# A change to a kernel

A Trainium2 kernel in raw Bass. Each change is traced through the code before it is run; then its result is given, and at the end why.

## The inputs

From the reference program:

~~~python
kernel_name = 'mk_adj_resnorm_d4_adj_r2_ce3f48'
~~~

The reference program's inputs, by name, type and shape:

~~~text
x: float32 [5120, 64]
adj: float32 [5120, 5120]
L0_gnn_W_u: float32 [64, 64]
L0_gnn_diag_u: float32 [2048]
L0_gnn_par_u: float32 [2]
L0_gnn_W_i: float32 [64, 64]
L0_gnn_diag_i: float32 [3072]
L0_gnn_par_i: float32 [2]
L0_gnn_ln_gamma: float32 [64]
L0_gnn_ln_beta: float32 [64]
L2_gnn_W: float32 [128, 64]
L2_gnn_b: float32 [64]
L3_gnn_weight: float32 [4, 64, 64]
L3_gnn_bias: float32 [64]
~~~

## The kernel

This version passes the check below. Parts that the changes do not touch are left out, as marked.

~~~python
from contextlib import ExitStack
import concourse.bass as bass
from concourse import mybir
F32 = mybir.dt.float32
ALU = mybir.AluOpType
ACT = mybir.ActivationFunctionType
AX = mybir.AxisListType
P = 128
LN_EPS = 1e-5
L2_EPS = 1e-12
def build(nc, x, adj, w_u, diag_u, par_u, w_i, diag_i, par_i, gamma, beta, l2_w, l2_b, l3_w, l3_b, out):
    N, F = x.shape
    BLK = 512
    NB = N // BLK
    TB = BLK // P
    NT = N // P
    UB = diag_u.shape[0] // BLK
    UT = UB * TB
    SWEEPS = 6
    HEAD = (0, 2, 3, 2, 2, 2)
    SLOW_ENDS = (1, 2)
    QUICK_ENDS = (3, 4)
    LATE_HEAD, SWAPPED = 2, 1
    SOON_BEGUN, SOON_H = 3, {(1, 1): 7, (2, 2): 8}
    FAR_UNTIL = (15, 3)
    REACH = 12
    HOLD, HELD = (3, 5), 3
    HT = TB // 2
    RING, NAT, NAT_FAR = 12, 6, 2
    IN_QUARTERS = 3
    SLOTS, BASE_SLOT, FAR_SLOT = 16, 16, 17
    BLOCKS = NB * NB
    COLUMN = NB // 2
    BEHIND, BEHIND_LAST, COLUMNS_PER_STEP = 10, 6, 2
    assert NB % 2 == 0 and RING >= NB + 2 and RING + NAT - NAT_FAR == SLOTS
    at_dram = nc.dram_tensor("a_transposed", [NB, NB, P, TB * BLK], F32, kind="Internal").ap()
    a_blocks = adj.rearrange("(t p) j -> p t j", p=P)
    x_rows = x.rearrange("(t p) f -> p t f", p=P)
    out_rows = out.rearrange("(t p) f -> p t f", p=P)
    ctx = ExitStack()
    with ctx:
        def sb(name, shape, dt=F32):
            return ctx.enter_context(nc.sbuf_tensor(name, shape, dt))
        def pb(name):
            return ctx.enter_context(nc.psum_tensor(name, [P, BLK], F32))
        def two_banks(name):
            return ctx.enter_context(nc.psum_tensor(name, [P, 2 * BLK], F32))
        def sem(name):
            return ctx.enter_context(nc.semaphore(name))
        blk = sb("blk", [P, SLOTS, TB, BLK])
        rows = sb("rows", [P, NT, F])
        part = sb("part", [P, N])
        row_part = sb("row_part", [P, NT, NB])
        inv_deg = sb("inv_deg", [P, NT])
        u_rows = sb("u_rows", [P, TB, F])
        u_turned = sb("u_turned", [P, BLK])
        ta, tb_, tc, centred = (sb(f"temp{k}", [P, TB, F]) for k in range(4))
        out_rows_centred = [centred, tb_]
        stats = sb("stats", [P, TB, nc.vector.BN_STATS_DIM])
        mean_var = sb("mean_var", [P, TB, nc.vector.BN_AGGR_DIM])
        row_sum = sb("row_sum", [P, TB])
        power_in = sb("power_in", [P, TB])
        power_out = sb("power_out", [P, TB])
        ident = sb("ident", [P, P])
        w0 = sb("w0", [P, 2, 2, F])
        first_copy = sb("first_copy", [P, 1])
        x_close = sb("x_close", [P, TB, F])
        u_last = x_close
        turn2 = sb("turn2", [P, 2, F])
        turn3 = sb("turn3", [P, 3, F])
        w3_copy = sb("w3_copy", [P, F])
        diag_flat = sb("diag_flat", [NT, P])
        diag = sb("diag", [P, NT])
        par = sb("par", [P, 2, 2])
        par_prod = sb("par_prod", [P, 2])
        vec = sb("vec", [P, 4, F])
        minus_half = sb("minus_half", [P, TB])
        with nc.sbuf_tensor("nat_far", [P, NAT_FAR, TB, BLK], F32) as nat_far, \
                nc.sbuf_tensor("e", [P, NT, F], F32) as e_rows:
            pass
        vectors = sb("vectors", [P, NT, 2, F])
        with nc.sbuf_tensor("early_blk", [P, TB, BLK], F32) as early_blk:
            pass
        base = sb("base", [P, NT, F])
        ps_pair = [two_banks(f"ps_turn{k}") for k in range(2)]
        ps_t = [ps_pair[k // 2][:, k % 2 * BLK:(k % 2 + 1) * BLK] for k in range(TB)]
        ps_u = [pb(f"ps_u{k}") for k in range(2)]
        ps_h = [pb(f"ps_h{k}") for k in range(2)]
        back_halves = [ps[:, :].rearrange("p (t h f) -> p t f h", t=TB, h=2) for ps in ps_u]
        ps_both = ps_u
        ps_last_h = ps_h + [ps_u[1], ps_t[3]]
        ps_own = ps_h + [ps_t[2], ps_u[0], ps_t[3]]
        yw = [[ps_t[n][:, :].rearrange("p (t k f) -> p t k f", t=TB, k=2)[:, :, k, :] for k in range(2)]
              for n in range(2)]
        yw_wide = [ps_t[n][:, :].rearrange("p (t g) -> p t g", t=TB) for n in range(2)]
        yw_three = [ps_pair[n][:, :].rearrange("p (t g) -> p t g", t=TB) for n in range(2)]
        y_halves = [ps_t[n][:, :].rearrange("p (t h f) -> p t f h", t=TB, h=2) for n in range(2)]
        ps_xt = ps_t[3]
        x_in_turned = [u_turned[:, 0:HT * P], part[:, 0:HT * P]]
        diag_in = ps_u[1][:, BLK - NT:BLK]
        xw_in = [ps[:, HT * P:TB * P] for ps in ps_h]
        consts_loaded = sem("consts_loaded")
        par_u_loaded = sem("par_u_loaded")
# ... lines 104 to 110 left out
        x_closed = sem("x_closed")
        xt_ready = sem("xt_ready")
        xt_copied = sem("xt_copied")
        xw_ready = sem("xw_ready")
        xw_used = sem("xw_used")
        e_ready = sem("e_ready")
        nat_loaded = [sem(f"nat_loaded{k}") for k in range(NAT)]
        quarter_loaded = [[sem(f"quarter_loaded{n}_{c}") for c in range(TB - 1)] for n in range(IN_QUARTERS)]
        nat_summed = sem("nat_summed")
        u_added = sem("u_added")
        u_copied = sem("u_copied")
        u_back = sem("u_back")
        u_ready = sem("u_ready")
        turned = sem("turned")
        at_evacuated = sem("at_evacuated")
        at_stored = [sem(f"at_stored{k}") for k in range(RING)]
        multiplied = sem("multiplied")
        h_added = sem("h_added")
        last_h_done = sem("last_h_done")
        hy_ready = sem("hy_ready")
        raw_loaded = [sem(f"raw_loaded{k}") for k in range(FAR_SLOT + NAT_FAR)]
        block_done = sem("block_done")
        own_copied = sem("own_copied")
        kept = sem("kept")
        own_added = sem("own_added")
        last_added = sem("last_added")
        y_added = sem("y_added")
        y_back = sem("y_back")
        y_used = sem("y_used")
        var_ready = sem("var_ready")
        pow_ready = sem("pow_ready")
# ... lines 142 to 147 left out
        N_CONSTS, N_WEIGHTS = 4, 12
        N_ROOTS = 6 * NB
        MERGED = (1, 2)
        def at(s, r):
            return NB - 1 - r if s % 2 == 0 else r
        BOTH, END, BEGIN, LAST = range(4)
        SPLIT = 4
        blocks = []
        after, mid, ahead = {}, {}, {}
        def then(what, s, r, where=None):
            after.setdefault(len(blocks), []).append((what, s, r))
            if where is not None:
                where.setdefault(len(blocks), []).append((what, s, r))
        for s in range(SWEEPS):
# ... lines 162 to 176 left out
                def diagonal(rows):
                    for r in rows:
                        blocks.append((s, r, r, BEGIN))
                        then("keep", s, r)
                def column(c):
                    diagonal([c])
                    if c == 0 and s == SOON_BEGUN:
                        for r in range(1, head + 1):
                            then("turn", s, r, ahead)
                    blocks.extend((s, r, c, BEGIN) for r in range(c + 1, head + 1))
                    if s == LATE_HEAD and c + 2 <= head:
                        then("turn", s, c + 2, ahead)
# ... lines 189 to 256 left out
        for s in MERGED:
            first = HEAD[s] + 2
            for r in range(NB):
# ... lines 260 to 270 left out
                after.setdefault(b, []).append(("copy_x", s, r))
        group = [(("both", "both", "own", "last")[which], s, r) for s, r, q, which in blocks]
        def own_bank(s, r):
            if s == 0:
                return 3 - r % 2
            if s in MERGED and r <= HEAD[s]:
                return (0, 1, 2, 4)[r]
            return r % 2
        def opens(b):
            return group[b] not in group[:b]
        def closes(b):
            return group[b] not in group[b + 1:]
        in_both = [(s, r) for s in range(1, SWEEPS - 1) for r in range(HEAD[s] + 1, NB)]
        def n_kept(s, r):
            return sum(k <= (s, r) for k in in_both)
        copied = [(s, r) for s in range(SWEEPS - 1) for r in range(NB) if s not in MERGED or (s, r) not in in_both]
        added = [(s, r) for s in range(SWEEPS - 1) for r in range(NB) if s in MERGED or (s, r) in in_both]
        diagonals = [(s, r) for s, r, q, which in blocks if r == q and which == BEGIN]
        def n_copied(s, r):
            return sum(k in copied for k in diagonals[:diagonals.index((s, r)) + 1])
        def n_added(s, r):
            return sum(k in added for k in diagonals[:diagonals.index((s, r)) + 1])
# ... lines 293 to 297 left out
        def nat_slot(n):
            return RING + n % NAT if n % NAT < NAT - NAT_FAR else None
        def nat(n):
            return nat_far[:, n % NAT - (NAT - NAT_FAR)] if nat_slot(n) is None else blk[:, nat_slot(n)]
        left_turned = {n % RING: n for n in range(BLOCKS - RING, BLOCKS)}
        left_nat = {FAR_SLOT + n % NAT - (NAT - NAT_FAR) if nat_slot(n) is None else nat_slot(n): n
                    for n in range(BLOCKS - NAT, BLOCKS)}
        spans, span_of = [[(i, NB - 1), []] for i in range(NB)], []
        for b, (s, r, q, which) in enumerate(blocks):
            key = at(s, r), at(s, q)
            found = [n for n in range(len(spans)) if spans[n][0] == key
                     and (n < NB and not spans[n][1]
                          or spans[n][1] and (b - spans[n][1][-1] <= REACH or s in HOLD and q < r <= HELD))]
            if found:
                spans[found[-1]][1].append(b)
                span_of.append(found[-1])
            else:
                span_of.append(len(spans))
                spans.append([key, [b]])
        slot_of = [(BLOCKS - NB + i) % RING for i in range(NB)]
        last_use = [0] * (FAR_SLOT + NAT_FAR)
        last_use[BASE_SLOT] = -BLOCKS
        first_base = turn_at[3, 0]
        for slot in (*range(SLOTS), *range(FAR_SLOT, FAR_SLOT + NAT_FAR)):
            if slot in left_nat:
                last_use[slot] = left_nat[slot] - (2 + max(0, slot - FAR_SLOT)) * BLOCKS
            elif left_turned[slot] < BLOCKS - NB:
                last_use[slot] = left_turned[slot] - BLOCKS
            else:
                last_use[slot] = spans[left_turned[slot] % NB][1][-1]
# ... lines 328 to 331 left out
        for key, its in spans[NB:]:
            slot = min((n for n in range(len(last_use)) if its[-1] < free_until[n]), key=lambda n: last_use[n])
            assert last_use[slot] < its[0]
            slot_of.append(slot)
            loads.append((key, slot, last_use[slot]))
            load_no.append(sum(1 for l in loads if l[1] == slot))
            last_use[slot] = its[-1]
        def raw(slot):
            if slot >= FAR_SLOT:
                return nat_far[:, slot - FAR_SLOT]
            return early_blk[:, :, :] if slot == BASE_SLOT else blk[:, slot]
        def half(k):
            return slice(k % 2 * F, (k % 2 + 1) * F)
        def y_parts(s, r):
            return slice(0, P) if s == SWEEPS - 1 or r <= HEAD[s] else half(s - 1)
        def n_behind(n):
            return max(0, n + 1 - max(BEHIND_LAST, BEHIND - n // (COLUMNS_PER_STEP * NB)))
        @block.sync
        def _(sp):
            def store(n):
                j, i = divmod(n, NB)
                sp.wait_ge(at_evacuated, TB * (n + 1))
                sp.dma_start(at_dram[i, j], blk[:, n % RING].rearrange("p t n -> p (t n)"))\
                    .then_inc(at_stored[n % RING], 16)
            for n in range(BLOCKS):
                j, i = divmod(n, NB)
                if n >= NAT:
                    sp.wait_ge(turned, TB * (n - NAT + 1))
                    sp.wait_ge(u_added, n - NAT + 1)
                    sp.wait_ge(nat_summed, n - NAT + 1)
                if n < NB:
                    tiles = slice(n * TB, (n + 1) * TB)
                    sp.dma_start(rows[:, tiles, :], x_rows[:, tiles, :]).then_inc(x_loaded[n], 16)
                if n < IN_QUARTERS:
                    for c in range(TB):
                        sp.dma_start(nat(n)[:, c, :], a_blocks[:, n * TB + c, 0:BLK])\
                            .then_inc(quarter_loaded[n][c] if c < TB - 1 else nat_loaded[n], 16)
                else:
                    sp.dma_start(nat(n), a_blocks[:, i * TB:(i + 1) * TB, j * BLK:(j + 1) * BLK])\
                        .then_inc(nat_loaded[n % NAT], 16)
                for k in range(n_behind(n - 1), n_behind(n)):
                    store(k)
            n_there = [0] * RING
            def wait_stored(n):
                if n_there[n % RING] < n // RING + 1:
                    n_there[n % RING] = n // RING + 1
                    sp.wait_ge(at_stored[n % RING], 16 * n_there[n % RING])
            def load(n):
                (i, j), slot, b = loads[n]
                wait_stored(NB * j + i)
                if slot < RING:
                    wait_stored(left_turned[slot])
                if b >= 0:
                    sp.wait_ge(block_done, b + 1)
                elif slot == BASE_SLOT:
                    sp.wait_ge(u_added, BLOCKS)
                elif slot < RING:
                    sp.wait_ge(multiplied, left_turned[slot] + 1)
                else:
                    sp.wait_ge(turned, TB * (left_nat[slot] + 1))
                    sp.wait_ge(u_added, left_nat[slot] + 1)
                    sp.wait_ge(nat_summed, left_nat[slot] + 1)
                sp.dma_start(raw(slot).rearrange("p t n -> p (t n)"), at_dram[i, j])\
                    .then_inc(raw_loaded[slot], 16)
            begun = []
            for k in range(n_behind(BLOCKS - 1), BLOCKS):
                store(k)
                for n, (key, slot, b) in enumerate(loads):
# ... lines 400 to 402 left out
            for n in range(len(loads)):
                if n not in begun:
                    load(n)
            for r in range(NB):
                if r < NB - 1:
                    sp.wait_ge(out_scaled, r + 1)
                else:
                    sp.wait_ge(out_ready, 1)
                i = at(SWEEPS - 1, r)
                sp.dma_start(out_rows[:, i * TB:(i + 1) * TB, :], rows[:, i * TB:(i + 1) * TB, :])\
                    .then_inc(stored, 16)
            sp.wait_ge(stored, 16 * NB)
        @block.gpsimd
        def _(pool):
            nc.gpsimd.memset(ident[:, :], 0.0).then_inc(ident_ready, 1)
            pool.wait_ge(ident_ready, 1)
            nc.gpsimd.affine_select(out=ident[:, :], in_=ident[:, :], compare_op=ALU.not_equal, fill=1.0,
                                    base=0, pattern=[[-1, P]], channel_multiplier=1).then_inc(ident_ready, 1)
            with pool.Fori(0, N_ROOTS) as n:
                pool.wait_ge(var_ready, n + 1)
                nc.gpsimd.tensor_tensor(power_out[:, :], power_in[:, :], minus_half[:, :], ALU.pow)\
                    .then_inc(pow_ready, 1)
        @block.scalar
        def _(act):
            def const(dst, src, loaded=consts_loaded):
                act.dma_start(dst, src).then_inc(loaded, 16)
# ... lines 429 to 431 left out
            for h in range(2):
                const(w0[half(h), 0, h, :], w_u)
            const(par[:, 1, :], par_i.partition_broadcast(P), par_i_loaded)
            act.wait_ge(ident_ready, 2)
            nc.scalar.activation(first_copy[:, :], ident[:, 0:1], ACT.Copy)
            def load_rows_of_l0():
                for k, v in enumerate((gamma, beta, l2_b, l3_b)):
                    const(vec[:, k, :], v.partition_broadcast(P), weights_loaded)
            def load_turn_weights():
                y2, x2 = half(1), half(0)
                const(turn2[y2, 0, :], l2_w[F:2 * F, :], weights_loaded)
                const(turn2[x2, 0, :], l2_w[F:2 * F, :], weights_loaded)
                const(turn2[x2, 1, :], l2_w[0:F, :], weights_loaded)
                y3, x3 = half(2), half(3)
                const(turn3[y3, 0, :], l3_w[3], weights_loaded)
                const(turn3[x3, 0, :], l3_w[2], weights_loaded)
                const(turn3[x3, 1, :], l3_w[1], weights_loaded)
                const(turn3[x3, 2, :], l3_w[0], weights_loaded)
                const(w3_copy[x3, :], l3_w[3], weights_loaded)
            for n in range(BLOCKS):
                if n >= RING:
                    act.wait_ge(multiplied, n - RING + 1)
                    act.wait_ge(at_stored[n % RING], 16 * (n // RING))
                for t in range(TB):
                    act.wait_ge(turned, TB * n + t + 1)
                    nc.scalar.activation(blk[:, n % RING, t, :], ps_t[t][:, :], ACT.Copy)\
                        .then_inc(at_evacuated, 1)
                if n == 0:
                    for h in range(2):
                        const(w0[half(h), 1, h, :], w_i, w_i_loaded)
                if n == NB + 1:
                    load_rows_of_l0()
                if n == NB + 5:
                    load_turn_weights()
            def keep_own(b, s, r):
                act.wait_ge(block_done, b)
                act.wait_ge(y_back, NB * s + r + 1)
                i = at(s, r)
                parts = half(s) if s in MERGED else half(s - 1) if (s, r) in in_both else slice(0, P)
                nc.scalar.activation(part[parts, i * BLK:(i + 1) * BLK], ps_own[own_bank(s, r)][parts, :],
                                     ACT.Copy).then_inc(own_copied, 1)
            def scale_out(r):
                i = at(SWEEPS - 1, r)
                act.wait_ge(out_centred, r + 1)
                act.wait_ge(pow_ready, N_ROOTS - NB + r + 1)
                for t in range(TB):
                    mm = nc.scalar.activation(rows[:, i * TB + t, :], out_rows_centred[r % 2][:, t, :], ACT.Copy,
                                              scale=power_out[:, t:t + 1])
                mm.then_inc(out_scaled, 1)
            for b in sorted(after):
                for what, s, r in after[b]:
# ... lines 483 to 486 left out
                    if what == "copy_x":
# ... lines 488 to 491 left out
                        act.wait_ge(xt_ready, NB * s + r + 1)
                        x_in_part = part[half(s + 1), i * BLK:(i + 1) * BLK].rearrange("f (u k p) -> f k u p", k=2, p=P)
                        for k in range(2):
                            mm = nc.scalar.activation(x_in_part[:, k],
                                                      ps_xt[half(k), 0:HT * P].rearrange("f (u p) -> f u p", u=HT),
                                                      ACT.Copy)
                        mm.then_inc(xt_copied, 1)
        @block.tensor
        def _(pe):
            pe.wait_ge(ident_ready, 2)
            def turn_diag():
                pe.wait_ge(consts_loaded, 16 * N_CONSTS)
                pe.matmul(diag_in, diag_flat[:, :], ident[0:NT, 0:NT], start=True, stop=True)\
                    .then_inc(diag_turned, 1)
            def turn_x_in(i):
                pe.wait_ge(x_loaded[i], 16)
                if i > 1:
                    pe.wait_ge(xw_used, i - 1)
                for u in range(HT):
                    mm = pe.transpose(ps_h[i % 2][:, u * P:(u + 1) * P],
                                      rows[:, i * TB + 2 * u:i * TB + 2 * u + 2, :].rearrange("p t f -> p (t f)"),
                                      ident[:, :])
                mm.then_inc(xt_ready, 1)
            def times_w(i):
                pe.wait_ge(xt_copied, i + 1)
                if i == 0:
                    pe.wait_ge(w0_cleared, 1)
                pe.wait_ge(w_i_loaded if i >= UB else consts_loaded, 32 if i >= UB else 16 * N_CONSTS)
                for u in range(HT):
                    mm = pe.matmul(xw_in[i % 2][:, u * P:(u + 1) * P], x_in_turned[i % 2][:, u * P:(u + 1) * P],
                                   w0[:, int(i >= UB)].rearrange("p k f -> p (k f)"), start=True, stop=True)
                mm.then_inc(xw_ready, 1)
            def turn_block(n):
                pe.wait_ge(nat_loaded[n % NAT], 16 * (n // NAT + 1))
                for t in range(TB):
                    if n > 0:
                        pe.wait_ge(at_evacuated, TB * (n - 1) + t + 1)
                    for c in range(TB):
                        mm = pe.transpose(ps_t[t][:, c * P:(c + 1) * P], nat(n)[:, c, t * P:(t + 1) * P],
                                          ident[:, :])
                    mm.then_inc(turned, 1)
            def turn_quarters(n, between={}):
                for c in range(TB):
                    if c < TB - 1:
                        pe.wait_ge(quarter_loaded[n][c], 16)
                    else:
                        pe.wait_ge(nat_loaded[n], 16)
                    for t in range(TB):
                        if c == 0 and n > 0:
                            pe.wait_ge(at_evacuated, TB * (n - 1) + t + 1)
                        mm = pe.transpose(ps_t[t][:, c * P:(c + 1) * P], nat(n)[:, c, t * P:(t + 1) * P], ident[:, :])
                        if c == TB - 1:
                            mm.then_inc(turned, 1)
                    if c in between:
                        between[c]()
            def u_part(n):
                j, i = divmod(n, NB)
                pe.wait_ge(nat_loaded[n % NAT], 16 * (n // NAT + 1))
                if j == 0:
                    pe.wait_ge(e_ready, i + 1)
                elif j > 1 and i == 0:
                    pe.wait_ge(u_ready, j - 1)
                for c in range(TB):
                    mm = pe.matmul(ps_u[j % 2][half(c), :], e_rows[:, i * TB + c, :], nat(n)[:, c, :],
                                   start=i == 0 and c < 2, stop=i == NB - 1 and c >= TB - 2)
                mm.then_inc(u_added, 1)
            def u_turn_back(j):
                pe.wait_ge(u_copied, j + 1)
                for t in range(TB):
                    mm = pe.transpose(ps_u[j % 2][:, t * P:(t + 1) * P], u_turned[:, t * P:(t + 1) * P], ident[:, :])
                mm.then_inc(u_back, 1)
            def h_part(n):
                pe.wait_ge(u_ready, n // NB + 1)
                pe.wait_ge(at_evacuated, TB * (n + 1))
                if n > 1:
                    pe.wait_ge(h_added, n - 1)
                for t in range(TB):
                    mm = pe.matmul(ps_h[n % 2][half(t), :], u_rows[:, t, :], blk[:, n % RING, t, :],
                                   start=t < 2, stop=t >= TB - 2)
                mm.then_inc(multiplied, 1)
            for k in range(16):
                pe.transpose(ps_h[1][:, k % TB * P:(k % TB + 1) * P], ident[:, :], ident[:, :])
            def first_e():
                turn_diag()
                times_w(0)
            def first_u():
                u_part(0)
                times_w(1)
            turn_x_in(0)
            turn_quarters(0, {1: first_e})
            turn_x_in(1)
            turn_quarters(1, {0: first_u})
            for n in range(1, NB):
                if n + 1 < NB:
                    turn_x_in(n + 1)
                u_part(n)
                if n + 1 < NB:
                    times_w(n + 1)
                if n + 1 < IN_QUARTERS:
                    turn_quarters(n + 1)
                else:
                    turn_block(n + 1)
            for p in range(COLUMN, BLOCKS // 2):
                u_part(2 * p)
                u_part(2 * p + 1)
                if p % COLUMN == 0:
                    u_turn_back(p // COLUMN - 1)
                if p > COLUMN:
                    turn_block(2 * p)
                turn_block(2 * p + 1)
                if p == BLOCKS // 2 - 1:
                    u_turn_back(NB - 1)
                h_part(2 * p - NB)
                h_part(2 * p + 1 - NB)
            pe.wait_ge(u_ready, NB)
            TURN = {2: turn2[:, :, :].rearrange("p k f -> p (k f)"), 3: turn3[:, :, :].rearrange("p k f -> p (k f)")}
            def turn(s, r):
                i, n = at(s, r), NB * s + r
                if r > 0:
                    pe.wait_ge(y_added, (NB - 1) * (s - 1) + r)
                    if r == NB - 1 and s in SLOW_ENDS:
                        pe.wait_ge(last_added, SLOW_ENDS.index(s) + 1)
                else:
                    pe.wait_ge(own_copied, n_copied(s - 1, NB - 1))
                    if n_added(s - 1, NB - 1) > 0:
                        pe.wait_ge(own_added, n_added(s - 1, NB - 1))
                    if s - 1 in MERGED:
                        pe.wait_ge(xt_copied, NB * s)
                pe.wait_ge(y_used, n if s == 3 and r == 0 else n - 1)
                if s not in TURN:
                    for t in range(TB):
                        mm = pe.transpose(ps_t[n % 2][:, t * P:(t + 1) * P],
                                          part[:, i * BLK + t * P:i * BLK + (t + 1) * P], ident[:, :])
                    mm.then_inc(y_back, 1)
                    return
                dst = yw_three[n % 2][:, :, 0:3 * F] if s == 3 else yw_wide[n % 2]
                for t in range(TB):
                    mm = pe.matmul(dst[:, t, :], part[:, i * BLK + t * P:i * BLK + (t + 1) * P],
                                   TURN[s], start=True, stop=True)
                mm.then_inc(y_back, 1)
            def turn_x(s, r):
                m = NB * (s - MERGED[0]) + r
# ... lines 634 to 641 left out
                for u in range(HT):
                    mm = pe.transpose(ps_xt[:, u * P:(u + 1) * P],
                                      x_close[:, 2 * u:2 * u + 2, :].rearrange("p t f -> p (t f)"), ident[:, :])
                mm.then_inc(xt_ready, 1)
            DO = {"turn": turn, "turn_x": turn_x}
            def multiply_block(b):
# ... lines 648 to 657 left out
                if start and group[b][0] == "own":
                    before = own_before[s, r]
                    if before is not None:
                        pe.wait_ge(own_copied, n_copied(*before))
                        if n_added(*before) > 0:
# ... lines 663 to 680 left out
                for t in range(TB):
# ... lines 682 to 684 left out
                    vs = vectors[:, at(s, q) * TB + t]
                    first, last = start and t == 0, stop and t == TB - 1
                    if which == BOTH:
                        left, acc = vs.rearrange("p h f -> p (h f)"), bank[:, :]
                    else:
                        k = s if which == BEGIN else s - 1
                        left = vs[:, k % 2, :]
                        acc = bank[half(t), :]
                        first, last = start and t < 2, stop and t >= TB - 2
                    mm = pe.matmul(acc, left, tiles[:, t, :], start=first, stop=last)
                mm.then_inc(block_done, 1)
            def last_h_part(e, half_way=None):
                if e < 2:
                    pe.wait_ge(h_added, BLOCKS - NB + e - 1)
                elif e >= len(ps_last_h):
                    pe.wait_ge(hy_ready, e - len(ps_last_h) + 1)
                for t in range(TB):
                    if t == HT and half_way is not None:
                        half_way()
                    mm = pe.matmul(ps_last_h[e % len(ps_last_h)][half(t), :], u_last[:, t, :],
                                   blk[:, (BLOCKS - 1 - e) % RING, t, :],
                                   start=t < 2, stop=t >= TB - 2)
                mm.then_inc(last_h_done, 1)
            row_0 = [[b for b in range(len(blocks)) if blocks[b][0] == 0 and blocks[b][1] == r]
                     for r in range(NB - 2)]
            pe.wait_ge(at_evacuated, TB * BLOCKS)
            def turn_h(e):
                i = NB - 1 - e
                pe.wait_ge(hy_ready, e + 1)
                if e > 1:
                    pe.wait_ge(y_used, e - 1)
                for t in range(TB):
                    mm = pe.transpose(ps_t[e % 2][:, t * P:(t + 1) * P],
                                      part[:, i * BLK + t * P:i * BLK + (t + 1) * P], ident[:, :])
                mm.then_inc(y_back, 1)
            last_h_part(0)
            last_h_part(1, lambda: turn_h(0))
            for e in range(NB):
                if e > 0:
                    turn_h(e)
                for k in range(2 if e == 0 else e + 4, min(e + 5, NB)):
                    if k not in SOON_H.values():
                        last_h_part(k)
                for b in row_0[e - 1] if 1 <= e <= NB - 2 else ():
# ... lines 729 to 736 left out
        def _(dve):
            V = nc.vector
            V.memset(w0[half(0), :, 1, :], 0.0)
            V.memset(w0[half(1), :, 0, :], 0.0)
            dve.drain().then_inc(w0_cleared, 1)
            V.memset(minus_half[:, :], -0.5)
            V.memset(turn2[half(1), 1, :], 0.0)
            V.memset(turn3[half(2), 1:3, :], 0.0)
            def by_pairs(t):
                return t[:, :, :].rearrange("p (t k) f -> p k t f", k=2)
            def copy_x_in(i):
                dve.wait_ge(xt_ready, i + 1)
                if i > 1:
                    dve.wait_ge(xw_ready, i - 1)
                V.tensor_copy(x_in_turned[i % 2], ps_h[i % 2][:, 0:HT * P]).then_inc(xt_copied, 1)
            def make_e(i):
                tiles = slice(i * TB, (i + 1) * TB)
                dve.wait_ge(xw_ready, i + 1)
                V.tensor_tensor(ta[:, :, :], xw_in[i % 2].rearrange("p (t f) -> p t f", t=TB),
                                diag[:, tiles].unsqueeze(2).broadcast_to([P, TB, F]), ALU.mult)
                dve.drain().then_inc(xw_used, 1)
                V.tensor_tensor(e_rows[:, tiles, :], rows[:, tiles, :], ta[:, :, :], ALU.add).then_inc(e_ready, 1)
                dve.drain()
            def add_h(n):
                cols = slice(n % NB * BLK, (n % NB + 1) * BLK)
                dve.wait_ge(multiplied, n + 1)
                if n < NB:
                    V.tensor_copy(part[:, cols], ps_h[n % 2][:, :]).then_inc(h_added, 1)
                else:
                    V.tensor_tensor(part[:, cols], part[:, cols], ps_h[n % 2][:, :], ALU.add)\
                        .then_inc(h_added, 1)
            def copy_u(j):
                dve.wait_ge(u_added, NB * (j + 1))
                V.tensor_copy(u_turned[:, :], ps_u[j % 2][:, :]).then_inc(u_copied, 1)
            def copy_u_rows(j):
                dve.wait_ge(u_back, j + 1)
                V.reduce_sum((u_rows if j < NB - 1 else u_last)[:, :, :], back_halves[j % 2], AX.X).then_inc(u_ready, 1)
            def sum_rows(n):
                j, i = divmod(n, NB)
                dve.wait_ge(nat_loaded[n % NAT], 16 * (n // NAT + 1))
                V.reduce_sum(row_part[:, i * TB:(i + 1) * TB, j], nat(n), AX.X).then_inc(nat_summed, 1)
            def double_x(i):
                dve.wait_ge(weights_loaded, 16 * N_WEIGHTS)
                x_i = rows[:, i * TB:(i + 1) * TB, :]
                V.scalar_tensor_tensor(out=x_i, in0=x_i, scalar=2.0,
                                       in1=vec[:, 1, :].unsqueeze(1).broadcast_to([P, TB, F]),
                                       op0=ALU.mult, op1=ALU.add)
            def weigh_diag(k, tiles):
                V.tensor_tensor(par_prod[:, k:k + 1], par[:, k, 0:1], par[:, k, 1:2], ALU.mult)
                dve.drain()
                dve.wait_ge(diag_turned, 1)
                V.tensor_scalar(diag[:, tiles], diag_in[:, tiles], par_prod[:, k:k + 1], None, ALU.mult)
                dve.drain()
            copy_x_in(0)
            dve.wait_ge(par_u_loaded, 16)
            weigh_diag(0, slice(0, UT))
            make_e(0)
            for n in range(NB):
                if n + 1 < NB:
                    copy_x_in(n + 1)
                for c in range(TB - 1 if n < IN_QUARTERS else 0):
                    dve.wait_ge(quarter_loaded[n][c], 16)
                sum_rows(n)
                if n == 1:
                    dve.wait_ge(par_i_loaded, 16)
                    weigh_diag(1, slice(UT, NT))
                if n + 1 < NB:
                    make_e(n + 1)
            copy_u(0)
            for p in range(COLUMN, BLOCKS // 2):
                sum_rows(2 * p)
                sum_rows(2 * p + 1)
                if p % COLUMN == 0:
                    copy_u_rows(p // COLUMN - 1)
                if p % COLUMN == COLUMN - 1:
                    copy_u(p // COLUMN)
                if p == BLOCKS // 2 - 1:
                    copy_u_rows(NB - 1)
                add_h(2 * p - NB)
                add_h(2 * p + 1 - NB)
                if 0 <= p - 3 * COLUMN < NB:
                    double_x(p - 3 * COLUMN)
            dve.drain()
            roots = [0]
            def ask_root():
                dve.drain().then_inc(var_ready, 1)
                roots[0] += 1
                return roots[0]
            def over_rows(v):
                return v.unsqueeze(2).broadcast_to([P, TB, F])
            def vec_rows(k):
                return vec[:, k, :].unsqueeze(1).broadcast_to([P, TB, F])
            def rows_of(t, i):
                return t[:, i * TB:(i + 1) * TB]
            def vectors_of(k, i):
                return rows_of(vectors, i)[:, :, k % 2, :]
            def moments(src):
                for t in range(TB):
                    V.bn_stats(stats[:, t, :], src[:, t, :])
                dve.drain()
                for t in range(TB):
                    V.bn_aggr(mean_var[:, t, :], stats[:, t, :])
                dve.drain()
            def norm(src, dst, meanwhile=None):
                moments(src)
                V.tensor_scalar(power_in[:, :], mean_var[:, :, 1], LN_EPS, None, ALU.add)
                asked = ask_root()
                V.tensor_tensor(centred[:, :, :], src[:, :, :], over_rows(mean_var[:, :, 0]), ALU.subtract)
                dve.drain()
                if meanwhile is not None:
                    meanwhile()
                dve.wait_ge(pow_ready, asked)
                V.tensor_tensor(dst, centred[:, :, :], over_rows(power_out[:, :]), ALU.mult)
            def times_plus(dst, left, by_row, right):
                for t in range(TB):
                    V.scalar_tensor_tensor(out=dst[:, t, :], in0=left[:, t, :], scalar=by_row[:, t:t + 1],
                                           in1=right[:, t, :], op0=ALU.mult, op1=ALU.add)
            def end_l0(i, n, meanwhile=None, soon=None):
                x_i = rows_of(rows, i)
                dve.wait_ge(y_back, n + 1)
                V.reduce_sum(ta[:, :, :], y_halves[n % 2], AX.X)
                dve.drain().then_inc(y_used, 1)
                moments(ta)
# ... lines 860 to 864 left out
                dve.drain()
                if soon is not None:
                    soon()
                dve.wait_ge(pow_ready, asked)
# ... lines 869 to 872 left out
            def end_l1(i, n, meanwhile=None, soon=None):
                x_i = vectors_of(0, i)
                V.tensor_scalar(tb_[:, :, :], x_i, 0.9, 1.0, ALU.mult, ALU.add)
                dve.wait_ge(y_back, n + 1)
                V.reduce_sum(tc[:, :, :], y_halves[n % 2], AX.X)
                dve.drain().then_inc(y_used, 1)
                V.scalar_tensor_tensor(out=ta[:, :, :], in0=tc[:, :, :], scalar=0.01, in1=x_i,
                                       op0=ALU.mult, op1=ALU.mult)
                dve.drain()
                V.reduce_sum(row_sum[:, :], ta[:, :, :], AX.X)
                dve.drain()
                V.tensor_tensor(ta[:, :, :], tb_[:, :, :], over_rows(row_sum[:, :]), ALU.subtract)
                dve.drain()
                if soon is not None:
                    soon()
                norm(ta, vectors_of(1, i), meanwhile)
# ... lines 889 to 914 left out
            def end_t1(i, n, meanwhile=None, soon=None):
                V.tensor_tensor(ta[:, :, :], vectors_of(2, i), vec_rows(3), ALU.add)
                dve.drain()
                dve.wait_ge(y_back, n + 1)
                V.tensor_copy(vectors_of(3, i), yw_three[n % 2][:, :, 0:F]).then_inc(rows_ready, 1)
                V.tensor_copy(rows_of(base, i), yw_three[n % 2][:, :, F:2 * F])
                V.tensor_tensor(rows_of(rows, i), yw_three[n % 2][:, :, 2 * F:3 * F], ta[:, :, :], ALU.add)
                dve.drain().then_inc(y_used, 1)
            def end_t2(i, n, meanwhile=None, soon=None):
                y = (ta, tc)[n % 2]
                dve.wait_ge(y_back, n + 1)
                V.reduce_sum(y[:, :, :], y_halves[n % 2], AX.X)
                dve.drain().then_inc(y_used, 1)
                V.tensor_tensor(vectors_of(4, i), y[:, :, :], rows_of(base, i), ALU.add).then_inc(rows_ready, 1)
# ... lines 929 to 947 left out
            ENDS = (None, end_l1, end_l2, end_t1, end_t2, end_l3)
            def add_last_h(e):
                cols = slice((NB - 1 - e) * BLK, (NB - e) * BLK)
                dve.wait_ge(last_h_done, e + 1)
                V.tensor_tensor(part[:, cols], part[:, cols], ps_last_h[e % len(ps_last_h)][:, :], ALU.add)
                dve.drain().then_inc(hy_ready, 1)
            def add_ahead(e):
                if e + 2 < NB:
                    add_last_h(e + 2)
            def meanwhile_l0(e):
                add_ahead(e)
                for k in range(NAT_FAR):
                    if e == NB - (k + 1) * TB:
                        dve.wait_ge(block_done, free_until[FAR_SLOT + k])
# ... lines 962 to 979 left out
            def add_halves(dst, cols, bank, k):
                V.tensor_tensor(dst[half(k), cols], dst[half(k), cols], bank[half(k), :], ALU.add)
                dve.drain()
                return V.tensor_tensor(dst[half(k), cols], dst[half(k), cols], bank[half(k + 1), :], ALU.add)
            def add_y(s, r):
# ... lines 985 to 987 left out
                else:
                    dve.wait_ge(block_done, max(b for b in range(len(blocks)) if group[b] == ("both", s, r)) + 1)
                dve.wait_ge(own_copied, n_copied(s - 1, NB - 1 - r))
                if n_added(s - 1, NB - 1 - r) > 0:
# ... lines 992 to 999 left out
            def add_last(s, r):
                cols = slice(at(s, r) * BLK, (at(s, r) + 1) * BLK)
                dve.wait_ge(y_added, (NB - 1) * (s - 1) + r)
                dve.wait_ge(block_done, max(b for b in range(len(blocks)) if group[b] == ("last", s, r)) + 1)
                if s - 1 in MERGED:
                    add_halves(part, cols, ps_both[(r + 1) % 2], s - 1).then_inc(last_added, 1)
                    return
                V.tensor_tensor(part[:, cols], part[:, cols], ps_both[(r + 1) % 2][:, :], ALU.add)\
                    .then_inc(last_added, 1)
            keep_at = {(s, r): b for b, events in after.items() for what, s, r in events if what == "keep"}
            def keep_both(s, r):
                cols, parts = slice(at(s, r) * BLK, (at(s, r) + 1) * BLK), half(s)
                dve.wait_ge(y_back, NB * s + r + 1)
                V.tensor_copy(part[parts, cols], ps_both[r % 2][parts, :]).then_inc(kept, 1)
# ... lines 1014 to 1037 left out
                        def first_rows():
                            for k in early:
                                add_y(s, k)
# ... lines 1041 to 1059 left out
_INS = ["x", "adj", "L0_gnn_W_u", "L0_gnn_diag_u", "L0_gnn_par_u", "L0_gnn_W_i", "L0_gnn_diag_i", "L0_gnn_par_i",
        "L0_gnn_ln_gamma", "L0_gnn_ln_beta", "L2_gnn_W", "L2_gnn_b", "L3_gnn_weight", "L3_gnn_bias"]
def kernel(**inputs):
# ... lines 1063 to 1067 left out
    for name in _INS:
        a = np.ascontiguousarray(inputs[name])
        arrays[f"in_{name}"] = a
        args.append(nc.dram_tensor(f"in_{name}", a.shape, mybir.dt.from_np(a.dtype), kind="ExternalInput").ap())
    out = nc.dram_tensor("out_0", arrays["in_x"].shape, F32, kind="ExternalOutput").ap()
# ... lines 1073 to 1076 left out
~~~

## The check

Each version is built for the chip and then run in the instruction-level simulator with its race detector on. The run must end, and the outputs must be finite and agree with the reference within bounds. A version can fail by a data race, a semaphore race, a deadlock, NaN or inf, wrong values, a read of memory that it has not written, or a refusal by the build. The simulator fills memory that was never written with NaN and refuses most reads of bytes that still belong to an earlier tile. The race detector takes semaphore waits and drains, with what follows from them, as order. Queue order serves between TensorE's matmuls and transposes, except in the row-tile case below; on another engine it does not order a compute instruction's write after an earlier compute instruction's read, whatever the distance. It also counts as data races, when nothing orders them, two engines on one PSUM bank and 32-partition quadrant, reads included; two matmuls from different row tiles of one tiling mode into one bank and quadrant; and two Pool instructions in which different Q7 cores both read or both write the same 16 partitions, the cores being counted from each operand's start partition. A wait on an engine's compute instruction covers its earlier compute instructions. Most reads of SBUF or PSUM bytes last written under another tensor's name are refused, padding included.

## Change 1, to the kernel above

~~~diff
--- before.py
+++ after.py
@@ -27,7 +27,7 @@
     HOLD, HELD = (3, 5), 3
     HT = TB // 2
     RING, NAT, NAT_FAR = 12, 6, 2
-    IN_QUARTERS = 3
+    IN_QUARTERS, GROUP = 3, 4
     SLOTS, BASE_SLOT, FAR_SLOT = 16, 16, 17
     BLOCKS = NB * NB
     COLUMN = NB // 2
@@ -123,6 +123,7 @@
         u_ready = sem("u_ready")
         turned = sem("turned")
         at_evacuated = sem("at_evacuated")
+        last_bank_evacuated = sem("last_bank_evacuated")
         at_stored = [sem(f"at_stored{k}") for k in range(RING)]
         multiplied = sem("multiplied")
         h_added = sem("h_added")
@@ -344,13 +345,20 @@
             return slice(k % 2 * F, (k % 2 + 1) * F)
         def y_parts(s, r):
             return slice(0, P) if s == SWEEPS - 1 or r <= HEAD[s] else half(s - 1)
+        groups = [range(n, min(n + GROUP, BLOCKS)) for n in range(NB, BLOCKS, GROUP)]
+        def n_evacuated(n, t):
+            return TB * (n + 1) - (TB - 1 - t) - max(0, n - NB) if n <= NB or t < TB - 1 else None
+        def act_evacuated(n):
+            return n_evacuated(n, TB - 1 if n <= NB else TB - 2)
         def n_behind(n):
             return max(0, n + 1 - max(BEHIND_LAST, BEHIND - n // (COLUMNS_PER_STEP * NB)))
         @block.sync
         def _(sp):
             def store(n):
                 j, i = divmod(n, NB)
-                sp.wait_ge(at_evacuated, TB * (n + 1))
+                sp.wait_ge(at_evacuated, act_evacuated(n))
+                if n > NB:
+                    sp.wait_ge(last_bank_evacuated, n - NB)
                 sp.dma_start(at_dram[i, j], blk[:, n % RING].rearrange("p t n -> p (t n)"))\
                     .then_inc(at_stored[n % RING], 16)
             for n in range(BLOCKS):
@@ -452,7 +460,7 @@
                 if n >= RING:
                     act.wait_ge(multiplied, n - RING + 1)
                     act.wait_ge(at_stored[n % RING], 16 * (n // RING))
-                for t in range(TB):
+                for t in range(TB if n <= NB else TB - 1):
                     act.wait_ge(turned, TB * n + t + 1)
                     nc.scalar.activation(blk[:, n % RING, t, :], ps_t[t][:, :], ACT.Copy)\
                         .then_inc(at_evacuated, 1)
@@ -525,11 +533,16 @@
                 pe.wait_ge(nat_loaded[n % NAT], 16 * (n // NAT + 1))
                 for t in range(TB):
                     if n > 0:
-                        pe.wait_ge(at_evacuated, TB * (n - 1) + t + 1)
+                        wait_evacuated(n - 1, t)
                     for c in range(TB):
                         mm = pe.transpose(ps_t[t][:, c * P:(c + 1) * P], nat(n)[:, c, t * P:(t + 1) * P],
                                           ident[:, :])
                     mm.then_inc(turned, 1)
+            def wait_evacuated(n, t):
+                if n > NB and t == TB - 1:
+                    pe.wait_ge(last_bank_evacuated, n - NB)
+                else:
+                    pe.wait_ge(at_evacuated, n_evacuated(n, t))
             def turn_quarters(n, between={}):
                 for c in range(TB):
                     if c < TB - 1:
@@ -562,7 +575,9 @@
                 mm.then_inc(u_back, 1)
             def h_part(n):
                 pe.wait_ge(u_ready, n // NB + 1)
-                pe.wait_ge(at_evacuated, TB * (n + 1))
+                pe.wait_ge(at_evacuated, act_evacuated(n))
+                if n > NB:
+                    pe.wait_ge(last_bank_evacuated, n - NB)
                 if n > 1:
                     pe.wait_ge(h_added, n - 1)
                 for t in range(TB):
@@ -591,18 +606,27 @@
                     turn_quarters(n + 1)
                 else:
                     turn_block(n + 1)
-            for p in range(COLUMN, BLOCKS // 2):
-                u_part(2 * p)
-                u_part(2 * p + 1)
-                if p % COLUMN == 0:
-                    u_turn_back(p // COLUMN - 1)
-                if p > COLUMN:
-                    turn_block(2 * p)
-                turn_block(2 * p + 1)
-                if p == BLOCKS // 2 - 1:
+            def turn_group(four):
+                for n in four:
+                    if n > NB:
+                        turn_block(n)
+            u_turn_back(0)
+            for four in groups:
+                last = four[-1] == BLOCKS - 1
+                for n in four:
+                    u_part(n)
+                if last:
+                    turn_group(four)
                     u_turn_back(NB - 1)
-                h_part(2 * p - NB)
-                h_part(2 * p + 1 - NB)
+                for n in four:
+                    if n % NB == 0 and n != four[0]:
+                        u_turn_back(n // NB - 1)
+                for n in four:
+                    h_part(n - NB)
+                if not last:
+                    turn_group(four)
+                    if four[-1] % NB == NB - 1:
+                        u_turn_back(four[-1] // NB)
             pe.wait_ge(u_ready, NB)
             TURN = {2: turn2[:, :, :].rearrange("p k f -> p (k f)"), 3: turn3[:, :, :].rearrange("p k f -> p (k f)")}
             def turn(s, r):
@@ -707,7 +731,8 @@
                 mm.then_inc(last_h_done, 1)
             row_0 = [[b for b in range(len(blocks)) if blocks[b][0] == 0 and blocks[b][1] == r]
                      for r in range(NB - 2)]
-            pe.wait_ge(at_evacuated, TB * BLOCKS)
+            pe.wait_ge(at_evacuated, act_evacuated(BLOCKS - 1))
+            pe.wait_ge(last_bank_evacuated, BLOCKS - 1 - NB)
             def turn_h(e):
                 i = NB - 1 - e
                 pe.wait_ge(hy_ready, e + 1)
@@ -803,19 +828,31 @@
                 if n + 1 < NB:
                     make_e(n + 1)
             copy_u(0)
-            for p in range(COLUMN, BLOCKS // 2):
-                sum_rows(2 * p)
-                sum_rows(2 * p + 1)
-                if p % COLUMN == 0:
-                    copy_u_rows(p // COLUMN - 1)
-                if p % COLUMN == COLUMN - 1:
-                    copy_u(p // COLUMN)
-                if p == BLOCKS // 2 - 1:
+            def evacuate_last_bank(n):
+                dve.wait_ge(turned, TB * (n + 1))
+                dve.wait_ge(at_stored[n % RING], 16 * (n // RING))
+                V.tensor_copy(blk[:, n % RING, TB - 1, :], ps_t[TB - 1][:, :]).then_inc(last_bank_evacuated, 1)
+            for four in groups:
+                last = four[-1] == BLOCKS - 1
+                for n in four:
+                    sum_rows(n)
+                    if n % NB == 0:
+                        copy_u_rows(n // NB - 1)
+                    if n % NB == NB - 1:
+                        copy_u(n // NB)
+                if last:
+                    for n in four:
+                        evacuate_last_bank(n)
                     copy_u_rows(NB - 1)
-                add_h(2 * p - NB)
-                add_h(2 * p + 1 - NB)
-                if 0 <= p - 3 * COLUMN < NB:
-                    double_x(p - 3 * COLUMN)
+                for n in four:
+                    add_h(n - NB)
+                if not last:
+                    for n in four:
+                        if n > NB:
+                            evacuate_last_bank(n)
+                for n in four:
+                    if 0 <= n // 2 - 3 * COLUMN < NB and n % 2 == 1:
+                        double_x(n // 2 - 3 * COLUMN)
             dve.drain()
             roots = [0]
             def ask_root():
~~~

### Trace

1. Hunks in order.
- Constants: `GROUP = 4` added.
- New semaphore `last_bank_evacuated`, one more.
- Helpers: `groups`, the blocks in groups of four; `n_evacuated`, `act_evacuated`: values for `at_evacuated` waits.
- `store(n)`: two waits before the DMA out of `blk[:, n % RING]`.
- Scalar loop: banks 0..2 only when n > NB.
- `turn_block`: waits through `wait_evacuated`, before writes to `ps_t[t]`.
- `h_part`: same pair of waits before reading `blk`.
- PE main loop: by groups of four, with `u_turn_back`, `h_part` and `turn_group` reordered (`ps_u`, `ps_h`, `ps_t`, `u_rows`).
- PE after the loop: final waits changed.
- Vector loop: by groups; `evacuate_last_bank` reads `ps_t[3]` and writes `blk[:, n % 12, 3]`.

2. Sizes. BLK = 512, P = 128, TB = 4. `SOON_H` names k = 8 as a row below NB, `NB % 2 == 0`, and `RING >= NB + 2` with RING = 12, so NB = 10 and BLOCKS = 100. `groups` starts at 10: 10..13, 14..17, 18..21, ..., 94..97, 98..99. COLUMN is 5.

3. New operands. `V.tensor_copy(blk[:, n % RING, TB - 1, :], ps_t[TB - 1][:, :])` is a Vector read of fp32 PSUM into SBUF, 128 partitions by 512 elements on both sides. Legal. The bank is one of its own inside `ps_pair[1]`. All its bytes are written by the four transposes before `turned` reaches 4(n+1), which is what DVE waits for.

4. Is the DVE write to the `blk` slot ordered after the old readers? It waits for `at_stored[n % RING]`, 16 * (n // RING), covering the store of n-12. The other reader is `h_part(n-12)`. In a normal group DVE has first run `add_h(n-NB)`, whose wait is `multiplied` >= four[-1]-9, more than the n-11 required. In the last group evacuation precedes `add_h`; for n = 99 it needs 88, and `add_h(87)` in group 94..97 waited for 88. That slot write is covered.

5. `last_bank_evacuated` counts. Block 11 is the first DVE one and takes it to 1 = n-NB; block 99 takes it to 89, and the final PE wait is 89. `turn_block(12)` at t = 3 waits for 1. `turn_block(11)` at t = 3 goes to `at_evacuated` with `n_evacuated(10, 3)` = 44. This semaphore agrees.

6. `at_evacuated` counts. ACT runs `for t in range(TB if n <= NB else TB - 1)`, so blocks 0..10 give 11 * 4 = 44. Block 11 then takes it to 45, 46, 47, and block 12 to 48, 49, 50. Does `TB * (n + 1) - (TB - 1 - t) - max(0, n - NB)` give those numbers?
 - n = 10, t = 3: 44 - 0 - 0 = 44. Correct.
 - n = 11, t = 0: 48 - 3 - 1 = 44. The copy itself brings 45.
 - n = 11, t = 2: 48 - 1 - 1 = 46. The copy brings 47.
 - n = 50, t = 1: 204 - 2 - 40 = 162. The count after it is 44 + 3*39 + 2 = 163.
 - n = 99, t = 2: 400 - 1 - 89 = 310, while the total is 44 + 3*89 = 311.
The term `TB - 1 - t` already removes the current block's bank 3, and `n - NB` removes it again. Every wait for n > 10 is one too low.

7. What does the low value expose on PE? In group 10..13, `turn_group` runs blocks 11, 12, 13. Block 11's t = 0 transposes bring `turned` to 45, and ACT then reads `ps_t[0]`. PE continues through t = 1, 2, 3 of block 11 on waits of 42, 43, 44, then `turn_block(12)` at t = 0 executes `wait_evacuated(11, 0)`, a wait for 44. That was already met when block 10 was evacuated. The transposes of block 12 write `ps_t[0]` while ACT's read of block 11 from the same bank has no order against them. Might another wait supply it? `nat_loaded` of block 12 depends on block 6 only, and the intermediate waits reach 44 at most. At t = 1 the wait of 45 covers only ACT's bank 0 copy, not the bank 1 copy. Nothing closes it. The Trainium skill's page "PSUM — Partial Sum Buffer" says accesses by two engines to one bank and quadrant collide and must be guarded by semaphores.

8. The same number in `store(11)`: `sp.wait_ge(at_evacuated, act_evacuated(n))` is 46, plus `last_bank_evacuated` >= 1. ACT's copy of bank 2 into `blk[:, 11, 2]` is number 47. DVE's evacuation waits on `turned` and not on ACT, so it does not cover that copy. `h_part(11)` likewise waits for 46. PE's later waits for following blocks may cover some of these in queue order, but the store's wait itself does not.

9. Remaining places: is `u_rows` still protected? In group 18..21 PE does `u_part` for four blocks, then, for n = 20, `u_turn_back(1)`, then `h_part(8)` and `h_part(9)`. Both read `u_rows` of column 0. DVE's `copy_u_rows(1)` waits only for `u_back` >= 2, then writes `u_rows` by `reduce_sum`. The back-turn precedes those two `h_part`s on PE, so the write and their reads are unordered, and they may take column 1's values. The old order had `h_part(9)` before `u_turn_back(1)`. A second, independent race, also capable of giving wrong values.

10. Could a deadlock come earlier? `u_part(13)` needs the load of 13, which waits for block 7: turned, added and summed. `u_part(17)` needs block 11, turned in the preceding group. `u_turn_back(0)` needs `u_copied` 1, given by `copy_u(0)` ahead of DVE's groups. In the last group `copy_u(9)` comes before the DVE evacuations, and PE turns blocks before `u_turn_back(9)`. The stores in SP's queue at load n >= 80 reach block n-6, turned a group earlier. Low waits cannot add blocking. No cycle appears before block 12.

11. The omitted parts (`multiply_block`, `add_y`, the ends) are untouched and are not needed here. Weighing: the off-by-one in `n_evacuated` is met first, at `turn_block(12)` bank 0 against ACT's copy of block 11, unordered on every schedule. The `u_rows` race follows in group 18..21. Wrong values would be a later consequence. The forecast is a data race.

Verdict before the run: it fails with a data race (chance of passing: 2 in 100).

### Result

The version failed with a data race.

~~~text
PsumBankConflict: PSUM bank conflict (core 0): Activation READ(ps_turn0) and the earlier PE WRITE(ps_turn0) both use PSUM bank 0, partitions 0-31, and nothing orders them: the earlier instruction is PE instruction #329 and engine Activation is only synchronized with PE instructions through #313.
Prior Instruction I-2958 :  PE Matmult out=[dt.float32@ps_turn0_set+384:[[1024, 128], [1, 128]]] in=[dt.float32@ident_set:[[128, 128], [1, 128]], dt.float32@blk_set+26112:[[32768, 128], [1, 128]]] start_tensor_calc=True stop_tensor_calc=True is_transpose=True tile_size=(128, 128) tile_position=(0, 0)  update:S[turned]++1
Current Instruction I-1499 : ACT Activation wait:S[turned]>=45 out=[dt.float32@blk_set+22528:[[32768, 128], [1, 512]]] in=[dt.float32@ps_turn0_set:[[1024, 128], [1, 512]], 0, 1, 0] func=ActivationFunctionType.Copy  update:S[at_evacuated]++1
~~~

## Trying a fix

Steps 6 and 7 found it: Activation's `turned` >= 45 read of block 11's `ps_turn0` reaches only PE #313, while PE #329 belongs to block 12. `n_evacuated` must subtract only earlier DVE copies. Step 9's `u_rows` race needs `h_part(9)` back before `u_turn_back(1)`.

~~~diff
--- before.py
+++ after.py
@@ -348,5 +348,5 @@
         groups = [range(n, min(n + GROUP, BLOCKS)) for n in range(NB, BLOCKS, GROUP)]
         def n_evacuated(n, t):
-            return TB * (n + 1) - (TB - 1 - t) - max(0, n - NB) if n <= NB or t < TB - 1 else None
+            return TB * (n + 1) - (TB - 1 - t) - max(0, n - NB - 1) if n <= NB or t < TB - 1 else None
         def act_evacuated(n):
             return n_evacuated(n, TB - 1 if n <= NB else TB - 2)
@@ -622,5 +622,4 @@
                     if n % NB == 0 and n != four[0]:
                         u_turn_back(n // NB - 1)
-                for n in four:
                     h_part(n - NB)
                 if not last:
~~~

The waits become 45 for block 11's bank 0 and 311 for the total, exactly what ACT posts, so no wait exceeds its supply. In group 18..21, `h_part(8)` and `h_part(9)` need only `h_added` 8, given a group earlier, so moving `u_turn_back(1)` behind them closes no cycle; `u_back` then covers their reads of `u_rows`. The remaining risk is a third fault hidden in the reordered groups or in the left-out lines. A pass is likely. Chance of passing: 88 in 100.

The patched version passed the check.

The run confirms that the version with both hunks passes the check; neither hunk was run alone, and the patched version was not run on a chip. By the code the patch cures both faults. The forecast's "need only `h_added` 8" is false: the two calls also wait for `u_ready` and `at_evacuated`, though PE has already passed sufficient waits for both in group 10..13, so no cycle follows. Given up is the back-turn ahead of the old column's `h_part` calls; a `multiplied` wait in `copy_u_rows` would serve too.

## Why change 1 failed

A count that guards a bank must include the copy it stands for, unless another wait already orders that copy. Before the change, Scalar copied all four banks of every block, so `TB * (n - 1) + t + 1` named that copy exactly.

The PSUM page says a TensorE write and a ScalarE access to one bank and quadrant at once raise `PSUM_COLLISION`, and that colliding reads mostly get wrong data, so a chip would meet the fault whenever the two overlap. A late copy would take block 12's data. Neither was run on a chip.

The trace in hindsight. The forecast of a data race was right. Step 6 decided it by recounting `at_evacuated`, and step 7 carried it to the reported pair; both hold. The message settles step 7's question whether another wait orders block 12's transposes after the copy of block 11: none does. It also fits step 2's NB = 10, which was inferred from printed constants.

Step 9's second fault, `copy_u_rows(1)` against `h_part(8)` and `h_part(9)`, did not show in the reported message, and no run tested it alone. The code bears it out. Column 9 still lands in `u_last`, so the last group's earlier back-turn does not touch `u_rows`.

To carry over. When a change moves part of a loop's semaphore increments to another engine, recount the old semaphore for the first block after the switch, bank by bank, and compare each count with the formula that the waits use. When work is regrouped, also check whether a single buffer's next write is still ordered after its last readers.
